# A change to a kernel

A Trainium2 kernel in raw Bass. Each change is traced through the code before it is run; then its result is given, and at the end why.

## The inputs

From the reference program:

~~~python
kernel_name = 'mk_adj_resnorm_d1_adj_r2_44ead8'
_drawn_inputs = setup_inputs
def setup_inputs(seed: int=0):
    np.random.seed(seed)
    _w = jnp.asarray
    def _rec_inputs():
        import jax
        import jax.numpy as jnp
        _gk = jax.random.key(seed)
        x = -1.394e-06 + 0.9999 * jax.random.normal(jax.random.fold_in(_gk, 1), (4096, 256), jnp.float32)
        _a = jax.random.bernoulli(jax.random.fold_in(_gk, 2), 0.000976562, (4096, 4096))
        _a = jnp.logical_or(_a, jnp.swapaxes(_a, -1, -2))
        _a = jnp.logical_or(_a, jnp.eye(4096, dtype=bool))
        adj = _a
        return (x, adj)
    x, adj = _rec_inputs()
    def _L0_gnn_setup():
        import jax, jax.numpy as jnp
        import numpy as np
        import math
        N = 4096
        D_IN = 256
        LOCAL_D = 256
        GLOBAL_D = 256
        key = jax.random.key(seed)
        ks = jax.random.split(key, 16)
        s = 1.0 / math.sqrt(D_IN)
        adj = jax.random.bernoulli(ks[0], 0.01, (N, N))
        adj = adj | jnp.eye(N, dtype=bool)
        return {'adj_matrix': adj, 'x': jax.random.normal(ks[1], (N, D_IN), jnp.float32), 'masked_x': jax.random.normal(ks[2], (N, D_IN), jnp.float32), 'Wlq': jax.random.normal(ks[3], (D_IN, LOCAL_D), jnp.float32) * s, 'Wlk': jax.random.normal(ks[4], (D_IN, LOCAL_D), jnp.float32) * s, 'Wlv': jax.random.normal(ks[5], (D_IN, D_IN), jnp.float32) * s, 'blv': jax.random.normal(ks[6], (D_IN,), jnp.float32) * 0.01, 'Wgq': jax.random.normal(ks[7], (D_IN, GLOBAL_D), jnp.float32) * s, 'Wgk': jax.random.normal(ks[8], (D_IN, GLOBAL_D), jnp.float32) * s, 'Wgv': jax.random.normal(ks[9], (D_IN, D_IN), jnp.float32) * s, 'bgv': jax.random.normal(ks[10], (D_IN,), jnp.float32) * 0.01, 'Wes': jax.random.normal(ks[11], (D_IN, 1), jnp.float32) * s, 'Wev': jax.random.normal(ks[12], (D_IN, D_IN), jnp.float32) * s, 'bev': jax.random.normal(ks[13], (D_IN,), jnp.float32) * 0.01}
    _L0_gnn_all = _L0_gnn_setup()
    _L0_gnn_in = {k: v for k, v in _L0_gnn_all.items() if k in ('masked_x', 'Wlq', 'Wlk', 'Wlv', 'blv', 'Wgq', 'Wgk', 'Wgv', 'bgv', 'Wes', 'Wev', 'bev')}
    del _L0_gnn_all
    return {'x': x, 'adj': adj, 'L0_gnn_masked_x': _L0_gnn_in['masked_x'], 'L0_gnn_Wlq': _L0_gnn_in['Wlq'], 'L0_gnn_Wlk': _L0_gnn_in['Wlk'], 'L0_gnn_Wlv': _L0_gnn_in['Wlv'], 'L0_gnn_blv': _L0_gnn_in['blv'], 'L0_gnn_Wgq': _L0_gnn_in['Wgq'], 'L0_gnn_Wgk': _L0_gnn_in['Wgk'], 'L0_gnn_Wgv': _L0_gnn_in['Wgv'], 'L0_gnn_bgv': _L0_gnn_in['bgv'], 'L0_gnn_Wes': _L0_gnn_in['Wes'], 'L0_gnn_Wev': _L0_gnn_in['Wev'], 'L0_gnn_bev': _L0_gnn_in['bev']}
def setup_inputs(seed=0):
    import zlib
    import numpy as np
    out = dict(_drawn_inputs(seed))
    spreads = {}
    factors = {'L0_gnn_blv': 8.0,
     'L0_gnn_Wgq': 8.0,
     'L0_gnn_Wgk': 8.0,
     'L0_gnn_Wgv': 50.544,
     'L0_gnn_bgv': 64.0,
     'L0_gnn_bev': 64.0}
    for name, (base, spread) in spreads.items():
        noise = np.random.default_rng([zlib.crc32(name.encode()), seed]).standard_normal(out[name].shape)
        drawn = base * np.exp(spread * noise) if base else spread * noise
        out[name] = jnp.asarray(drawn.astype(out[name].dtype))
    for name, factor in factors.items():
        out[name] = (out[name] * factor).astype(out[name].dtype)
    return out
~~~

## The kernel

This version passes the check below. Parts that the changes do not touch are left out, as marked.

~~~python
import concourse.bass as bass
from concourse import mybir
from concourse.alu_op_type import AluOpType as ALU
from contextlib import ExitStack
FP32 = mybir.dt.float32
F32R = mybir.dt.float32r
U8 = mybir.dt.uint8
ACT = mybir.ActivationFunctionType
AX = mybir.AxisListType.X
P = 128
N = 4096
D = 256
DC = D // P
KT = N // P
QB = 256
NB = N // QB
QT = QB // P
GK = 4
GW = GK * QB
GB = KT // GK
RING = 11
NG = NB * GB
VW = D + 2
EW = D + 2
ES = 2
EO = D + 4
OW = D + 1
LAG_EXP = 9
LAG_PV = 10
LW = 512
NL = N // LW
SCALE = 1.0 / 16.0
MASKED = -1e9
SQ = 32
NQ = P // SQ
EPS = 1e-5
def held_apart(eng, count, passed):
    if not isinstance(count, int):
        eng.sem_inc(passed, 1)
def build(nc, x, xT, mxT, mx, mask, w, out):
    ctx = ExitStack()
    with ctx:
        def sb(name, shape, dt, to=ctx):
            return to.enter_context(nc.sbuf_tensor(name, shape, dt))
        def pb(name, shape, to=ctx):
            return to.enter_context(nc.psum_tensor(name, shape, FP32))
        def sem(name):
            return ctx.enter_context(nc.semaphore(name))
        q_dram = nc.dram_tensor("queries", (NB, P, DC, QB), FP32, kind="Internal").ap()
        e_dram = nc.dram_tensor("self_values", (NB, P, QT, EO), FP32, kind="Internal").ap()
        rows_dram = nc.dram_tensor("biased_rows", (2, P, QT, D), FP32, kind="Internal").ap()
# ... lines 52 to 72 left out
def prologue(nc, sb, pb, sem, xT, mxT, w, mask, q_dram, e_dram, k_hi, k_lo, v_hi, v_lo, g_val, blv, one, consts,
             q_raw, q_in, mask_in, q_loaded, q_hi_done, q_split, mask_loaded):
    WARM = 3
    XS = 4
    AHEAD = 2
    own = ExitStack()
    with own:
        stage = sb("stage", [P, XS, DC, LW], FP32, own)
# ... lines 81 to 103 left out
        m_ps = pb("m_ps", [P, DC, D], own)
        g_ps = pb("g_ps", [P, 512], own)
        e_ps = pb("e_ps", [P, 2, 512], own)
        wlv_in, blv_in = sem("wlv_in"), sem("blv_in")
        lqk_in, global_in, self_in = sem("lqk_in"), sem("global_in"), sem("self_in")
        LB = LW // QB
        x_staged = [sem(f"x_staged_{n}") for n in range(XS)]
        first_staged = [sem(f"first_staged_half_{n}") for n in range(4)]
        bias_moved, second_low = sem("bias_moved"), sem("second_low")
        first_high, second_high, third_low = sem("first_high"), sem("second_high"), sem("third_low")
        m_staged = [sem("m_staged_even"), sem("m_staged_odd")]
        tidy = sem("tidy")
        wlv_split, wev_split = sem("wlv_split"), sem("wev_split")
        mm_made, mm_hi_done, mm_split = sem("mm_made"), sem("mm_hi_done"), sem("mm_split")
        key_hi, first_low, key_lo = sem("key_hi"), sem("first_low"), sem("key_lo")
# ... lines 119 to 128 left out
        LT = LW // P
        HL = NL // 2
        def pieces(eng, body):
            body(0, 0)
            body(1, 1)
            with eng.Fori(1, HL) as u:
                body(2 * u, 0)
                body(2 * u + 1, 1)
        def place(k):
            return 2 * (k % 2) + k // 2
        def made_values(i, k):
            return v_ps[:, i % 3, place(k)] if i % 3 < 2 else e_ps[:, k % 2, D * (k // 2):D * (k // 2 + 1)]
        def in_places(i):
            if i % 3 == 2:
                return e_ps[:].rearrange("p m (n d) -> p n m d", d=D)
            return v_ps[:, i % 3].rearrange("p (m n) d -> p n m d", m=2)
        def in_pairs(a):
            return a.rearrange("p (n m) d -> p n m d", m=2)
        def inner(i):
            return not isinstance(i, int) or i >= 0
        def prologue_sync(sp):
# ... lines 150 to 152 left out
            def wide(name):
                return w[name].rearrange("(a n) -> a n", a=1).broadcast_to([P, D])
            def square(name):
                return w[name].rearrange(rows, p=P)
            for n in range(4):
                half = slice(QB * (n % 2), QB * (n % 2 + 1))
                sp.dma_start(stage[:, n // 2, :, half], xs[:, n // 2, :, half]).then_inc(first_staged[n], 16)
            weights = {3: [(wlq[:], square("WlqT"), lqk_in), (wlk[:], square("WlkT"), lqk_in)],
                       4: [(wgk[:], square("Wgk"), global_in), (wgq[:], square("WgqT"), global_in)],
                       5: [(wgv[:], square("Wgv"), global_in), (wev[:, :, ES:EW], square("Wev"), self_in)],
                       6: [(wev[:, 0, 0:1], w["Wes"][0:P, :], self_in), (wev[:, 1, 0:1], w["Wes"][P:D, :], self_in)],
                       7: [(bgv[:], wide("bgv"), global_in), (bev[:, ES:EW], wide("bev"), self_in), (blv[:], wide("blv"), blv_in)]}
            for i in range(2, NL):
                if i == XS:
                    sp.wait_ge(first_low, 2)
                    sp.wait_ge(v_made, 1)
                if i == XS + 1:
# ... lines 170 to 172 left out
                if i > XS + 1:
                    sp.wait_ge(key_lo, i - XS - 1)
                sp.dma_start(stage[:, i % XS], xs[:, i]).then_inc(x_staged[i % XS], 16)
                for to, array, done in weights.get(i, []):
                    sp.dma_start(to, array).then_inc(done, 16)
            def load_m(i, h):
                if inner(i - 2):
                    sp.wait_ge(m_lo_done, i - 1)
                    held_apart(sp, i, sp_aside)
                else:
                    sp.wait_ge(key_lo, NL - XS + h - 1)
                sp.dma_start(stage[:, h], ms[:, bass.ds(i, 1)].squeeze(1)).then_inc(m_staged[h], 16)
            def store(i):
                for n in range(2):
                    sp.wait_ge(q_taken, DC * i + n + 1)
                    held_apart(sp, i, sp_aside)
                    sp.dma_start(q_dram[bass.ds(LB * i, LB), :, n].rearrange("b p n -> p b n"),
                                 q_out[:, n].rearrange("p (b n) -> p b n", n=QB)).then_inc(q_stored[n], 16)
                    sp.wait_ge(e_done, LT * i + QT * (n + 1))
                    held_apart(sp, i, sp_aside)
                    sp.dma_start(e_dram[bass.ds(LB * i + n, 1)].squeeze(0), e_out[:, QT * n:QT * (n + 1)]).then_inc(e_stored[n], 16)
# ... lines 194 to 205 left out
                store(i)
        def prologue_scalar(act):
            rows = "(c p) n -> p c n"
            act.dma_start(wlv[:], w["Wlv"].rearrange(rows, p=P)).then_inc(wlv_in, 16)
            def keys_high(i):
                act.wait_ge(x_staged[i % XS], 16 * (i // XS + (i % XS > 1)))
                for c in range(DC):
                    nc.scalar.activation(k_hi[:, c, LW * i:LW * (i + 1)], stage[:, i % XS, c], ACT.Copy,
                                         accum_out=x_sum[:, c, i:i + 1]).then_inc(key_hi, 1)
            def values_high(i):
                act.wait_ge(v_made, i + 1)
                nc.scalar.activation(in_pairs(v_hi[:, LT * i:LT * (i + 1), 0:D]), in_places(i), ACT.Copy).then_inc(v_hi_done, 1)
            def half_high(i, n, done):
                act.wait_ge(first_staged[2 * i + n], 16)
                for c in range(DC):
                    nc.scalar.activation(k_hi[:, c, LW * i + QB * n:LW * i + QB * (n + 1)], stage[:, i, c, QB * n:QB * (n + 1)], ACT.Copy,
                                         accum_out=x_sum[:, c, i + NL * n:i + NL * n + 1]).then_inc(done, 1)
            act.wait_ge(wlv_in, 16)
            nc.scalar.activation(wlv_hi[:], wlv[:], ACT.Copy).then_inc(wlv_split, 1)
            half_high(0, 1, first_high)
            half_high(1, 0, second_high)
# ... lines 227 to 231 left out
            act.wait_ge(mm_made, 1)
            nc.scalar.activation(mm_hi[:], m_ps[:], ACT.Copy, scale=SCALE).then_inc(mm_hi_done, 1)
            for i in range(NL - AHEAD, NL - 1):
                values_high(i)
            def rows_high(i, h):
                act.wait_ge(m_staged[h], 8 * (i - h) + 16)
                if inner(i - 2):
                    act.wait_ge(e_made, LT * (i - 1))
                nc.scalar.activation(m_hi[h][:], stage[:, h], ACT.Copy).then_inc(m_hi_done, 1)
            def take_queries(i, c, before=True):
                act.wait_ge(q_made, DC * i + c + 1)
                if before:
                    act.wait_ge(q_stored[c], 16 * i)
                nc.scalar.activation(q_out[:, c], q_ps[:, c], ACT.Copy).then_inc(q_taken, 1)
            rows_high(0, 0)
            act.wait_ge(g_score_in, 1)
            act.wait_ge(self_in, 64)
            nc.scalar.activation(wev_hi[:], wev[:], ACT.Copy).then_inc(wev_split, 1)
            values_high(NL - 1)
            act.wait_ge(g_val_made, 1)
# ... lines 252 to 263 left out
            act.wait_ge(q_loaded, 16)
            nc.scalar.activation(q_in[:, 0, 0], q_raw[:], ACT.Copy).then_inc(q_hi_done, 1)
            for c in range(DC):
                take_queries(NL - 1, c)
        def prologue_gpsimd(pool):
            nc.gpsimd.memset(one[:], 1.0).then_inc(tidy, 1)
            nc.gpsimd.memset(consts[:], -0.5).then_inc(tidy, 1)
            nc.gpsimd.memset(bev[:, 0:ES], 0.0).then_inc(tidy, 1)
            nc.gpsimd.memset(e_out[:, :, EW:EO], 1.0).then_inc(tidy, 1)
            nc.gpsimd.memset(g_val[:, D:OW], 1.0).then_inc(tidy, 1)
        def prologue_vector(dve):
            nc.vector.memset(zeros[:], 0.0).then_inc(zeros_made, 1)
            dve.wait_ge(tidy, 5)
            nc.vector.tensor_copy(v_hi[:, :, D:VW], one[:, 0:2].unsqueeze(1).broadcast_to([P, KT, 2])).then_inc(tidy, 1)
            dve.wait_ge(wlv_in, 16)
            dve.wait_ge(wlv_split, 1)
            nc.vector.tensor_tensor(wlv_lo[:], wlv[:], wlv_hi[:], ALU.subtract).then_inc(wlv_split, 1)
            def half_low(i, n, high, count, done):
                half = slice(QB * n, QB * (n + 1))
                at = slice(LW * i + QB * n, LW * i + QB * (n + 1))
                dve.wait_ge(high, count)
                nc.vector.tensor_tensor(k_lo[:, :, at], stage[:, i, :, half], k_hi[:, :, at], ALU.subtract).then_inc(done, 1)
            half_low(0, 1, first_high, DC, first_low)
            half_low(1, 0, second_high, DC, second_low)
            half_low(0, 0, first_high, 2 * DC, first_low)
            half_low(1, 1, second_high, 2 * DC, second_low)
            def keys_low(i):
                at = slice(LW * i, LW * (i + 1))
                if i == 2:
                    for c, done in ((0, third_low), (1, key_lo)):
                        dve.wait_ge(key_hi, DC * (i - 2) + c + 1)
                        nc.vector.tensor_tensor(k_lo[:, c, at], stage[:, i, c], k_hi[:, c, at], ALU.subtract).then_inc(done, 1)
                    return
                dve.wait_ge(key_hi, DC * (i - 1))
                nc.vector.tensor_tensor(k_lo[:, :, at], stage[:, i % XS], k_hi[:, :, at], ALU.subtract).then_inc(key_lo, 1)
            def values_low(i):
                dve.wait_ge(v_hi_done, i + 1)
                at = slice(LT * i, LT * (i + 1))
                nc.vector.tensor_tensor(in_pairs(v_lo[:, at]), in_places(i), in_pairs(v_hi[:, at, 0:D]), ALU.subtract).then_inc(v_lo_done, 1)
            def rows_low(i, h):
                dve.wait_ge(m_hi_done, i + 1)
                if inner(i - 2):
                    dve.wait_ge(e_made, LT * (i - 1))
                nc.vector.tensor_tensor(m_lo[h][:], stage[:, h], m_hi[h][:], ALU.subtract).then_inc(m_lo_done, 1)
            for i in range(2, NL - 1):
                keys_low(i)
# ... lines 310 to 340 left out
            def self_bias(i, before=True):
                for t in range(LT):
                    dve.wait_ge(e_made, LT * i + t + 1)
                    if before and t % QT == 0:
                        dve.wait_ge(e_stored[t // QT], 16 * i)
                    nc.vector.tensor_tensor(e_out[:, t, 0:EW], e_ps[:, t % 2, 0:EW], bev[:], ALU.add).then_inc(e_done, 1)
# ... lines 347 to 358 left out
        def prologue_tensor(pe):
            def product(out, hi, lo, rhs_hi, rhs_lo):
                steps = [(c, a, b) for c in range(DC) for a, b in ((hi, rhs_hi), (hi, rhs_lo), (lo, rhs_hi))]
                for n, (c, a, b) in enumerate(steps):
                    last = nc.tensor.matmul(out, a(c), b(c), start=(n == 0), stop=(n == len(steps) - 1))
                return last
            def first_values():
                pe.wait_ge(first_staged[0], 16)
                pe.wait_ge(wlv_in, 16)
                for k in range(LT // 2):
                    for c in range(DC):
                        nc.tensor.matmul(made_values(0, k), stage[:, 0, c, P * k:P * (k + 1)], wlv[:, c],
                                         start=(c == 0), stop=(c == DC - 1))
                passes = [(k_hi, wlv_hi, wlv_split, 1), (k_hi, wlv_lo, wlv_split, 2), (k_lo, wlv_hi, first_low, 1)]
                pe.wait_ge(first_high, DC)
                for n, (keys, weights, done, count) in enumerate(passes):
                    pe.wait_ge(done, count)
                    for k in range(LT // 2, LT):
                        at = slice(k * P, (k + 1) * P)
                        for c in range(DC):
                            last = nc.tensor.matmul(made_values(0, k), keys[:, c, at], weights[:, c],
                                                    start=(n == 0 and c == 0), stop=(n == 2 and c == DC - 1))
                last.then_inc(v_made, 1)
            def values(i, tiles):
# ... lines 383 to 387 left out
                    if i > 2:
                        pe.wait_ge(v_lo_done, i - 2)
                for k in tiles:
                    if i == 1 and k % (LT // 2) == 0:
                        pe.wait_ge(second_low, 2 * k // LT + 1)
                    at = slice((LT * i + k) * P, (LT * i + k + 1) * P)
                    last = product(made_values(i, k), lambda c: k_hi[:, c, at], lambda c: k_lo[:, c, at],
# ... lines 395 to 431 left out
            def queries(i, h, j):
                if j == 0:
                    pe.wait_ge(m_hi_done, i + 1)
                    pe.wait_ge(m_lo_done, i + 1)
                if inner(i - 1):
                    pe.wait_ge(q_taken, DC * (i - 1) + j + 1)
                at = slice(P * j, P * (j + 1))
                product(q_ps[:, j], lambda c: mm_hi[:, c, at], lambda c: mm_lo[:, c, at],
                        lambda c: m_hi[h][:, c], lambda c: m_lo[h][:, c]).then_inc(q_made, 1)
            def self_values(i, h, t):
                at = slice(P * t, P * (t + 1))
                if inner(i - 1) or t >= 2:
                    pe.wait_ge(e_done, LT * i + t - 1)
                product(e_ps[:, t % 2, 0:EW], lambda c: m_hi[h][:, c, at], lambda c: m_lo[h][:, c, at],
                        lambda c: wev_hi[:, c], lambda c: wev_lo[:, c]).then_inc(e_made, 1)
            def body(i, h):
                for j in range(DC):
                    queries(i, h, j)
                    if inner(i - 1):
                        for t in range(2 * j, 2 * j + 2):
                            self_values(i, h, t)
                if not inner(i - 1):
                    pe.wait_ge(wev_split, 2)
                    for t in range(LT):
                        self_values(i, h, t)
# ... lines 457 to 461 left out
def attention(nc, sb, pb, sem, x, mx, mask, out, q_dram, e_dram, rows_dram, k_hi, k_lo, v_hi, v_lo, g_val, blv, one, consts,
              q_raw, q_in, end_rows_in, mask_in, q_loaded, q_hi_done, q_split, mask_loaded, first, last_stores, m_lo_done, q_taken, e_done):
    with ExitStack() as early:
        ring = sb("ring", [P, RING, GW], FP32, early)
    p_lo = sb("p_lo", [P, RING, GW], F32R)
    p_hi = sb("p_hi", [P, 2, GW], F32R)
    top = sb("top", [P, GW], FP32)
# ... lines 469 to 492 left out
    scores_ready, pv_done = sem("scores_ready"), sem("pv_done")
    slot_filled, masked, shifted = sem("slot_filled"), sem("masked"), sem("shifted")
    top_steps, max_found, max_spread = sem("top_steps"), sem("max_found"), sem("max_spread")
    top_turned, quads_made, quads_moved, peak_moved = sem("top_turned"), sem("quads_made"), sem("quads_moved"), sem("peak_moved")
    exp_done, hi_ready = sem("exp_done"), sem("hi_ready")
# ... lines 498 to 507 left out
    ahead_loaded, ahead_biased, ahead_stored = sem("ahead_loaded"), sem("ahead_biased"), sem("ahead_stored")
    end_steps, end_rstd_made, end_rows, end_stored = sem("end_steps"), sem("end_rstd_made"), sem("end_rows"), sem("end_stored")
    FREE_EARLY = 4
    TOPS = GB + 2
    STAT = 2 * QT
    LB = NB - 1
    HALVED = (0, GB * LB)
    HW = GW // 2
    halves = [slice(0, HW), slice(HW, GW)]
    END_HIGH = 7
    END_SELF = (NG - LAG_PV - 1) % RING
    def first_of(t, n):
        return (t - n) // GB if t >= n and (t - n) % GB == 0 and (t - n) // GB < NB else None
    x_end, mx_end = end_rows_in[:, 0], end_rows_in[:, 1]
    e_end = ring[:, END_SELF, 0:QT * EO].rearrange("p (t d) -> p t d", d=EO)
    sum_end = top[:, 0:QT * OW].rearrange("p (t d) -> p t d", d=OW)
    def high(g):
        return p_hi[:, g % 2] if g < NG - 2 else p_lo[:, (g - END_HIGH) % RING]
    def own_values(e):
        return e_in if e < LB else e_end
    def sums(e, t):
        return o_ps[:, t] if e < LB else s_ps[:, 0, 512 * t:512 * (t + 1)]
    rows = "(b t p) d -> b p t d"
    x_rows, mx_rows, out_rows = (a.rearrange(rows, t=QT, p=P) for a in (x, mx, out))
    block = nc.Block()
    with block:
        @block.sync
        def _(sp):
            first["sync"](sp)
            def mask_group(g):
                if g < NG:
                    b, j = divmod(g, GB)
                    sp.wait_ge(masked, g - 1)
                    sp.dma_start(mask_in[:, g % 2], mask[b, j // 2][:, GW * (j % 2):GW * (j % 2 + 1)]).then_inc(mask_loaded[g % 2], 16)
            def rows_in(e):
                if e > 0:
                    sp.wait_ge(merged, QT * e)
                sp.dma_start(mx_in[:], mx_rows[e] if e < LB - 1 else rows_dram[0]).then_inc(mx_loaded, 16)
            def x_in(e):
                if e > 0:
                    sp.wait_ge(y_stored, 16 * e)
                sp.dma_start(y_rows[:], x_rows[e] if e < LB - 1 else rows_dram[1]).then_inc(x_loaded, 16)
            def end_in():
                sp.wait_ge(pv_done, NG - LAG_PV)
                sp.dma_start(e_end, e_dram[LB]).then_inc(end_self_loaded, 16)
            def end_rows_loads():
                sp.wait_ge(scores_ready, GB * LB)
                sp.dma_start(x_end, x_rows[LB]).then_inc(end_loaded, 16)
                sp.dma_start(mx_end, mx_rows[LB]).then_inc(end_loaded, 16)
            for b in range(NB + 2):
# ... lines 558 to 581 left out
                    sp.dma_start(e_in[:], e_dram[b - 1]).then_inc(e_loaded, 16)
                mask_group(GB * b + 5)
                if b == 1:
                    sp.wait_ge(ahead_biased, 2)
                    sp.dma_start(rows_dram[0], mx_in[:]).then_inc(ahead_stored, 16)
                    sp.dma_start(rows_dram[1], y_rows[:]).then_inc(ahead_stored, 16)
                    mask_group(GB * b + 6)
                    sp.wait_ge(ahead_stored, 32)
                if 0 <= b - 1 < LB:
                    rows_in(b - 1)
                for j in range(7 if b == 1 else 6, GB + 2):
                    mask_group(GB * b + j)
            for t in range(QT):
                sp.wait_ge(end_rows, t + 1)
# ... lines 596 to 653 left out
            def weigh_all(p):
                if p in HALVED:
                    weigh(p, 0, GK // 2)
                    weigh(p, GK // 2, GK).then_inc(pv_done, 1)
                else:
                    weigh(p, 0, GK).then_inc(pv_done, 1)
# ... lines 660 to 673 left out
        def _(dve):
            first["vector"](dve)
            def mask_scores(g):
                j = g % GB
                dve.wait_ge(scores_ready, g + 1)
                dve.wait_ge(slot_filled, g + 1)
                dve.wait_ge(mask_loaded[g % 2], 16 * (g // 2 + 1))
                nc.vector.copy_predicated(ring[:, g % RING], mask_in[:, g % 2],
                                          s_ps[:, j % 2]).then_inc(masked, 1)
            def running_max(g):
                c, i = divmod(g, GB)
                dve.wait_ge(masked, g + 1)
                if g == 1:
                    for done, count in last_stores:
                        dve.wait_ge(done, count)
                if i == 1:
                    nc.vector.tensor_tensor(top[:], ring[:, (g - 1) % RING], ring[:, g % RING], ALU.max).then_inc(top_steps, 1)
                else:
                    dve.wait_ge(top_steps, TOPS * c + i - 1)
                    nc.vector.tensor_tensor(top[:], top[:], ring[:, g % RING], ALU.max).then_inc(top_steps, 1)
            def fold_early(c):
                dve.wait_ge(top_steps, TOPS * c + GB - 2)
                nc.vector.tensor_tensor(top[:, 0:2 * QB], top[:, 0:2 * QB], top[:, 2 * QB:4 * QB],
                                        ALU.max).then_inc(top_steps, 1)
            def fold_max(c):
                g = GB * (c + 1) - 1
                dve.wait_ge(masked, g + 1)
                for n in range(2):
                    dve.wait_ge(top_steps, TOPS * c + GB - 1 + n)
                    nc.vector.tensor_tensor(top[:, 0:2 * QB], top[:, 0:2 * QB], ring[:, g % RING, halves[n]],
                                            ALU.max).then_inc(top_steps, 1)
                dve.wait_ge(top_steps, TOPS * c + GB + 1)
                nc.vector.tensor_tensor(top[:, 0:QB], top[:, 0:QB], top[:, QB:2 * QB], ALU.max).then_inc(top_steps, 1)
            def find_max(c):
                dve.wait_ge(top_steps, TOPS * (c + 1))
                nc.vector.transpose(top[:, QB:2 * QB], top[:, 0:QB]).then_inc(top_turned, 1)
                dve.wait_ge(top_turned, c + 1)
                nc.vector.tensor_reduce(quads[:, 0], top[:, QB:2 * QB].rearrange("p (b k) -> p b k", k=SQ),
                                        AX, ALU.max).then_inc(quads_made, 1)
                dve.wait_ge(quads_made, c + 1)
                for a in range(1, NQ):
                    nc.vector.tensor_reduce(quads[0:SQ, a], quads[SQ * a:SQ * (a + 1), 0].unsqueeze(2), AX, ALU.max).then_inc(quads_moved, 1)
                dve.wait_ge(quads_moved, (NQ - 1) * (c + 1))
                nc.vector.tensor_reduce(peak[0:SQ], quads[0:SQ].rearrange("p a b -> p b a"), AX, ALU.max).then_inc(max_found, 1)
                dve.wait_ge(max_found, c + 1)
                for a in range(1, NQ):
                    nc.vector.tensor_reduce(peak[SQ * a:SQ * (a + 1)], peak[0:SQ].unsqueeze(2), AX, ALU.max).then_inc(peak_moved, 1)
            def spread_max(c):
                dve.wait_ge(peak_moved, (NQ - 1) * (c + 1))
                if c > 1:
                    dve.wait_ge(shifted, GB * (c - 1))
                nc.vector.transpose(spread[:, QB * (c % 2):QB * (c % 2 + 1)].rearrange("p (b k) -> p b k", k=SQ),
                                    peak[:].unsqueeze(2).broadcast_to([P, QB // SQ, SQ])).then_inc(max_spread, 1)
            def shift_columns(g, at, done):
                s = ring[:, g % RING, at].rearrange("p (k q) -> p k q", q=QB)
                m = spread[:, QB * (g // GB % 2):QB * (g // GB % 2 + 1)].unsqueeze(1).broadcast_to([P, (at.stop - at.start) // QB, QB])
                nc.vector.tensor_tensor(s, s, m, ALU.subtract).then_inc(done, 1)
            def shift_scores(g):
                c, i = divmod(g, GB)
                if i == 0:
                    dve.wait_ge(max_spread, c + 1)
                if g in HALVED:
                    shift_columns(g, halves[0], half_shifted)
                    shift_columns(g, halves[1], shifted)
                else:
                    shift_columns(g, slice(0, GW), shifted)
            def low_columns(g, at, done):
                nc.vector.tensor_tensor(p_lo[:, g % RING, at], ring[:, g % RING, at], high(g)[:, at],
                                        ALU.subtract).then_inc(done, 1)
            def low_parts(g):
                if g in HALVED:
                    dve.wait_ge(half_hi_ready, HALVED.index(g) + 1)
                    dve.wait_ge(half_exp_done, HALVED.index(g) + 1)
                    low_columns(g, halves[0], half_lo_ready)
                    dve.wait_ge(hi_ready, g + 1)
                    dve.wait_ge(exp_done, g + 1)
                    low_columns(g, halves[1], lo_ready[g % 2])
                else:
                    dve.wait_ge(hi_ready, g + 1)
                    dve.wait_ge(exp_done, g + 1)
                    low_columns(g, slice(0, GW), lo_ready[g % 2])
# ... lines 755 to 768 left out
            def base(e, tiles=range(QT)):
                for t in tiles:
                    dve.wait_ge(self_made, QT * e + t + 1)
                    own = own_values(e)[:, t, ES:ES + OW]
                    nc.vector.scalar_tensor_tensor(own, g_val[:], part_w[:, e % 2, t, 2:3], own,
                                                   ALU.mult, ALU.add).then_inc(base_made, 1)
            def add_part(c):
                dve.wait_ge(part_taken, QT * (c + 1))
                dve.wait_ge(base_made, QT * (c + 1))
                nc.vector.tensor_tensor(total[:], total[:], e_in[:, :, ES:ES + OW], ALU.add).then_inc(part_added, 1)
            def add_bias(e):
                dve.wait_ge(part_added, e + 1)
                for t in range(QT):
                    nc.vector.scalar_tensor_tensor(total[:, t, 0:D], blv[:], total[:, t, D:OW], total[:, t, 0:D],
                                                   ALU.mult, ALU.add).then_inc(bias_added, 1)
            def bias_rows(to, op):
                dve.wait_ge(end_loaded, 32)
                nc.vector.tensor_tensor(to, to, blv[:].unsqueeze(1).broadcast_to([P, QT, D]), op).then_inc(biased, 1)
            def bias_ahead():
                dve.wait_ge(ahead_loaded, 32)
                wide = blv[:].unsqueeze(1).broadcast_to([P, QT, D])
                nc.vector.tensor_tensor(mx_in[:], mx_in[:], wide, ALU.subtract).then_inc(ahead_biased, 1)
                nc.vector.tensor_tensor(y_rows[:], y_rows[:], wide, ALU.add).then_inc(ahead_biased, 1)
            def merge(e):
                dve.wait_ge(part_added, e + 1)
                nc.vector.reciprocal(rden[:], total[:, :, D]).then_inc(rden_made, 1)
                if e < LB - 1:
                    dve.wait_ge(bias_added, QT * (e + 1))
                dve.wait_ge(rden_made, e + 1)
                dve.wait_ge(mx_loaded, 16 * (e + 1))
                for t in range(QT):
                    nc.vector.scalar_tensor_tensor(total[:, t, 0:D], total[:, t, 0:D], rden[:, t:t + 1], mx_in[:, t],
                                                   ALU.mult, ALU.max).then_inc(merged, 1)
            def add_rows(e):
                dve.wait_ge(merged, QT * (e + 1))
                dve.wait_ge(x_loaded, 16 * (e + 1))
                nc.vector.tensor_tensor(total[:, :, 0:D], total[:, :, 0:D], y_rows[:], ALU.add).then_inc(y_ready, 1)
            def moments(e):
                dve.wait_ge(y_ready, e + 1)
                for t in range(QT):
                    nc.vector.bn_stats(stats[:, t], total[:, t, 0:D]).then_inc(stat_steps, 1)
                dve.wait_ge(stat_steps, STAT * e + QT)
                if e > 0:
                    dve.wait_ge(rstd_steps, 2 * e)
                for t in range(QT):
                    nc.vector.bn_aggr(mean_var[:, t], stats[:, t]).then_inc(stat_steps, 1)
            def norm_shift(e):
                dve.wait_ge(stat_steps, STAT * (e + 1))
                dve.wait_ge(rstd_steps, 2 * (e + 1))
                if e > 0:
                    dve.wait_ge(normed, QT * e)
                nc.vector.scalar_tensor_tensor(shift[:], mean_var[:, :, 0], -1.0, rstd[:], ALU.mult, ALU.mult).then_inc(shift_ready, 1)
            def finish_sums(t):
# ... lines 822 to 831 left out
                nc.vector.scalar_tensor_tensor(y, y, end_rden[:, t:t + 1], mx_end[:, t],
                                               ALU.mult, ALU.max).then_inc(end_steps, 1)
                dve.wait_ge(end_steps, n + 3)
                nc.vector.tensor_tensor(y, y, x_end[:, t], ALU.add).then_inc(end_steps, 1)
# ... lines 836 to 841 left out
            def finish_rows():
                for t in range(QT):
                    dve.wait_ge(end_rstd_made, t + 1)
                    nc.vector.tensor_scalar(x_end[:, t], sum_end[:, t, 0:D], end_moments[:, t, 0:1], end_rstd[:, t:t + 1],
                                            ALU.subtract, ALU.mult).then_inc(end_rows, 1)
            for t in range(NG):
                i = t % GB
                if GB <= t < LAG_PV + 2:
                    continue
                if i == GB - 1 and t > 2 * GB:
                    shift_scores(t - GB)
                if i == GB - 1:
                    fold_early(t // GB)
                mask_scores(t)
                if i == GB - 1:
                    fold_max(t // GB)
                    if t == GB - 1:
                        mask_scores(GB)
                    find_max(t // GB)
                if LAG_PV + 2 <= t < 2 * GB - 1:
                    shift_scores(t - GB + 1)
# ... lines 863 to 882 left out
                    low_parts(t - LAG_EXP)
                if 0 < i < GB - 1:
                    running_max(t)
                if t == GB + 4:
                    bias_ahead()
                if (e := first_of(t, GB + 9)) is not None:
                    base(e)
# ... lines 890 to 932 left out
        def _(act):
            first["scalar"](act)
            def queries_high(b):
                act.wait_ge(q_loaded, 16 * (b + 1))
                if b > 1:
                    act.wait_ge(scores_ready, GB * (b - 1))
                nc.scalar.activation(q_in[:, b % 2, 0], q_raw[:], ACT.Copy).then_inc(q_hi_done, 1)
            def halved_exponentials(g):
                n = HALVED.index(g)
                s, hi = ring[:, g % RING], p_hi[:, g % 2]
                act.wait_ge(half_shifted, n + 1)
                if g > 1:
                    act.wait_ge(pv_done, g - 1)
                nc.scalar.activation(hi[:, halves[0]], s[:, halves[0]], ACT.Exp).then_inc(half_hi_ready, 1)
                nc.scalar.activation(s[:, halves[0]], s[:, halves[0]], ACT.Exp).then_inc(half_exp_done, 1)
                act.wait_ge(shifted, g + 1)
                nc.scalar.activation(hi[:, halves[1]], s[:, halves[1]], ACT.Exp).then_inc(hi_ready, 1)
                nc.scalar.activation(s[:, halves[1]], s[:, halves[1]], ACT.Exp).then_inc(exp_done, 1)
            def part_weights(e):
                act.wait_ge(negmax_made, e + 1)
                if e > 1:
                    act.wait_ge(base_made, QT * (e - 1))
                    act.wait_ge(part_taken, QT * (e - 1))
                for t in range(QT):
                    nc.scalar.activation(part_w[:, e % 2, t], tops[:, e % 2, t], ACT.Exp,
                                         bias=neg_max[:, t:t + 1]).then_inc(part_w_ready, 1)
            def self_part(e):
                act.wait_ge(part_w_ready, QT * (e + 1))
                for t in range(QT):
                    own = own_values(e)[:, t, ES:ES + OW]
                    nc.scalar.activation(own, own, ACT.Copy, scale=part_w[:, e % 2, t, 1:2]).then_inc(self_made, 1)
            def exponentials(g):
                act.wait_ge(shifted, g + 1)
                if g > 1:
                    act.wait_ge(pv_done, g - 1 if g < NG - 2 else g - END_HIGH + 1)
                nc.scalar.activation(high(g), ring[:, g % RING], ACT.Exp).then_inc(hi_ready, 1)
                nc.scalar.activation(ring[:, g % RING], ring[:, g % RING], ACT.Exp).then_inc(exp_done, 1)
                if g == GB * LB + 4:
                    part_weights(LB)
                if g == GB * LB + 5:
                    self_part(LB)
            def take_part(c):
                act.wait_ge(pv_done, GB * (c + 1))
                act.wait_ge(part_w_ready, QT * (c + 1))
                if c > 0:
                    act.wait_ge(normed, QT * c)
                for t in range(QT):
                    nc.scalar.activation(total[:, t], o_ps[:, t, 0:OW], ACT.Copy,
                                         scale=part_w[:, c % 2, t, 0:1]).then_inc(part_taken, 1)
            def normalise(e):
                act.wait_ge(shift_ready, e + 1)
                for t in range(QT):
                    nc.scalar.activation(y_rows[:, t], total[:, t, 0:D], ACT.Identity, bias=shift[:, t:t + 1],
                                         scale=rstd[:, t:t + 1]).then_inc(normed, 1)
# ... lines 987 to 1007 left out
        def _(pool):
            first["gpsimd"](pool)
            def fill(slot):
                nc.gpsimd.memset(ring[:, slot], MASKED).then_inc(slot_filled, 1)
            def queries_low(b):
                pool.wait_ge(q_hi_done, b + 1)
                nc.gpsimd.tensor_tensor(q_in[:, b % 2, 1], q_raw[:], q_in[:, b % 2, 0], ALU.subtract).then_inc(q_split, 1)
            def low_parts(g):
                pool.wait_ge(hi_ready, g + 1)
                pool.wait_ge(exp_done, g + 1)
                nc.gpsimd.tensor_tensor(p_lo[:, g % RING], ring[:, g % RING], p_hi[:, g % 2], ALU.subtract).then_inc(lo_ready[g % 2], 1)
            def refill(g):
                if g + RING < NG:
                    pool.wait_ge(pv_done, g + 1)
                    fill(g % RING)
            def inverse_std(e):
                pool.wait_ge(stat_steps, STAT * (e + 1))
                if e > 0:
                    pool.wait_ge(normed, QT * e)
                nc.gpsimd.tensor_scalar(var_eps[:], mean_var[:, :, 1], EPS, 1.0, ALU.add, ALU.mult).then_inc(rstd_steps, 1)
                pool.wait_ge(rstd_steps, 2 * e + 1)
                nc.gpsimd.tensor_tensor(rstd[:], var_eps[:], consts[:, 0:2], ALU.pow).then_inc(rstd_steps, 1)
            pool.wait_ge(m_lo_done, NL)
            for slot in range(FREE_EARLY):
                fill(slot)
            pool.wait_ge(e_done, NL * LW // P)
            for done, count in last_stores:
                pool.wait_ge(done, count)
            for slot in range(FREE_EARLY, RING):
                fill(slot)
# ... lines 1038 to 1046 left out
            for g in range(GB * LB + 2, GB * LB + 6, 2):
                pool.wait_ge(lo_ready[0], g // 2)
                low_parts(g)
            inverse_std(LB - 1)
# ... lines 1051 to 1053 left out
def kernel(**inputs):
# ... lines 1055 to 1059 left out
    def given(name, a):
        a = np.ascontiguousarray(a)
        arrays["in_" + name] = a
        return nc.dram_tensor("in_" + name, a.shape, mybir.dt.from_np(a.dtype), kind="ExternalInput").ap()
# ... lines 1064 to 1073 left out
    out = nc.dram_tensor("result", (N, D), FP32, kind="ExternalOutput").ap()
# ... lines 1075 to 1078 left out
~~~

## The check

Each version is built for the chip and then run in the instruction-level simulator with its race detector on. The run must end, and the outputs must be finite and agree with the reference within bounds. A version can fail by a data race, a semaphore race, a deadlock, NaN or inf, wrong values, a read of memory that it has not written, or a refusal by the build. The simulator fills memory that was never written with NaN and refuses most reads of bytes that still belong to an earlier tile.

## Change 1, to the kernel above

~~~diff
--- before.py
+++ after.py
@@ -104,13 +104,14 @@
         m_ps = pb("m_ps", [P, DC, D], own)
         g_ps = pb("g_ps", [P, 512], own)
         e_ps = pb("e_ps", [P, 2, 512], own)
-        wlv_in, blv_in = sem("wlv_in"), sem("blv_in")
+        wlv_in, blv_in = [sem(f"wlv_in_{c}") for c in range(DC)], sem("blv_in")
         lqk_in, global_in, self_in = sem("lqk_in"), sem("global_in"), sem("self_in")
         LB = LW // QB
         x_staged = [sem(f"x_staged_{n}") for n in range(XS)]
         first_staged = [sem(f"first_staged_half_{n}") for n in range(4)]
         bias_moved, second_low = sem("bias_moved"), sem("second_low")
         first_high, second_high, third_low = sem("first_high"), sem("second_high"), sem("third_low")
+        half_in = [sem(f"half_in_{c}") for c in range(DC)]
         m_staged = [sem("m_staged_even"), sem("m_staged_odd")]
         tidy = sem("tidy")
         wlv_split, wev_split = sem("wlv_split"), sem("wev_split")
@@ -154,7 +155,9 @@
                 return w[name].rearrange("(a n) -> a n", a=1).broadcast_to([P, D])
             def square(name):
                 return w[name].rearrange(rows, p=P)
-            for n in range(4):
+            for c in range(DC):
+                sp.dma_start(stage[:, 0, c, 0:QB], xs[:, 0, c, 0:QB]).then_inc(half_in[c], 16)
+            for n in range(1, 4):
                 half = slice(QB * (n % 2), QB * (n % 2 + 1))
                 sp.dma_start(stage[:, n // 2, :, half], xs[:, n // 2, :, half]).then_inc(first_staged[n], 16)
             weights = {3: [(wlq[:], square("WlqT"), lqk_in), (wlk[:], square("WlkT"), lqk_in)],
@@ -206,7 +209,8 @@
                 store(i)
         def prologue_scalar(act):
             rows = "(c p) n -> p c n"
-            act.dma_start(wlv[:], w["Wlv"].rearrange(rows, p=P)).then_inc(wlv_in, 16)
+            for c in range(DC):
+                act.dma_start(wlv[:, c], w["Wlv"].rearrange(rows, p=P)[:, c]).then_inc(wlv_in[c], 16)
             def keys_high(i):
                 act.wait_ge(x_staged[i % XS], 16 * (i // XS + (i % XS > 1)))
                 for c in range(DC):
@@ -216,11 +220,15 @@
                 act.wait_ge(v_made, i + 1)
                 nc.scalar.activation(in_pairs(v_hi[:, LT * i:LT * (i + 1), 0:D]), in_places(i), ACT.Copy).then_inc(v_hi_done, 1)
             def half_high(i, n, done):
-                act.wait_ge(first_staged[2 * i + n], 16)
+                if i + n > 0:
+                    act.wait_ge(first_staged[2 * i + n], 16)
                 for c in range(DC):
+                    if i + n == 0:
+                        act.wait_ge(half_in[c], 16)
                     nc.scalar.activation(k_hi[:, c, LW * i + QB * n:LW * i + QB * (n + 1)], stage[:, i, c, QB * n:QB * (n + 1)], ACT.Copy,
                                          accum_out=x_sum[:, c, i + NL * n:i + NL * n + 1]).then_inc(done, 1)
-            act.wait_ge(wlv_in, 16)
+            for c in range(DC):
+                act.wait_ge(wlv_in[c], 16)
             nc.scalar.activation(wlv_hi[:], wlv[:], ACT.Copy).then_inc(wlv_split, 1)
             half_high(0, 1, first_high)
             half_high(1, 0, second_high)
@@ -275,7 +283,8 @@
             nc.vector.memset(zeros[:], 0.0).then_inc(zeros_made, 1)
             dve.wait_ge(tidy, 5)
             nc.vector.tensor_copy(v_hi[:, :, D:VW], one[:, 0:2].unsqueeze(1).broadcast_to([P, KT, 2])).then_inc(tidy, 1)
-            dve.wait_ge(wlv_in, 16)
+            for c in range(DC):
+                dve.wait_ge(wlv_in[c], 16)
             dve.wait_ge(wlv_split, 1)
             nc.vector.tensor_tensor(wlv_lo[:], wlv[:], wlv_hi[:], ALU.subtract).then_inc(wlv_split, 1)
             def half_low(i, n, high, count, done):
@@ -363,10 +372,10 @@
                     last = nc.tensor.matmul(out, a(c), b(c), start=(n == 0), stop=(n == len(steps) - 1))
                 return last
             def first_values():
-                pe.wait_ge(first_staged[0], 16)
-                pe.wait_ge(wlv_in, 16)
-                for k in range(LT // 2):
-                    for c in range(DC):
+                for c in range(DC):
+                    pe.wait_ge(half_in[c], 16)
+                    pe.wait_ge(wlv_in[c], 16)
+                    for k in range(LT // 2):
                         nc.tensor.matmul(made_values(0, k), stage[:, 0, c, P * k:P * (k + 1)], wlv[:, c],
                                          start=(c == 0), stop=(c == DC - 1))
                 passes = [(k_hi, wlv_hi, wlv_split, 1), (k_hi, wlv_lo, wlv_split, 2), (k_lo, wlv_hi, first_low, 1)]
@@ -388,6 +397,8 @@
                     if i > 2:
                         pe.wait_ge(v_lo_done, i - 2)
                 for k in tiles:
+                    if i == 0 and k == LT // 2:
+                        pe.wait_ge(first_low, 2)
                     if i == 1 and k % (LT // 2) == 0:
                         pe.wait_ge(second_low, 2 * k // LT + 1)
                     at = slice((LT * i + k) * P, (LT * i + k + 1) * P)
@@ -508,10 +519,10 @@
     ahead_loaded, ahead_biased, ahead_stored = sem("ahead_loaded"), sem("ahead_biased"), sem("ahead_stored")
     end_steps, end_rstd_made, end_rows, end_stored = sem("end_steps"), sem("end_rstd_made"), sem("end_rows"), sem("end_stored")
     FREE_EARLY = 4
-    TOPS = GB + 2
     STAT = 2 * QT
     LB = NB - 1
     HALVED = (0, GB * LB)
+    HIGH_FIRST = (1, GB * LB + 1)
     HW = GW // 2
     halves = [slice(0, HW), slice(HW, GW)]
     END_HIGH = 7
@@ -521,6 +532,8 @@
     x_end, mx_end = end_rows_in[:, 0], end_rows_in[:, 1]
     e_end = ring[:, END_SELF, 0:QT * EO].rearrange("p (t d) -> p t d", d=EO)
     sum_end = top[:, 0:QT * OW].rearrange("p (t d) -> p t d", d=OW)
+    def first_top(c):
+        return (GB + 1) * c + (c > 0)
     def high(g):
         return p_hi[:, g % 2] if g < NG - 2 else p_lo[:, (g - END_HIGH) % RING]
     def own_values(e):
@@ -582,14 +595,16 @@
                     sp.dma_start(e_in[:], e_dram[b - 1]).then_inc(e_loaded, 16)
                 mask_group(GB * b + 5)
                 if b == 1:
+                    mask_group(GB * b + 6)
+                    mask_group(GB * b + 7)
                     sp.wait_ge(ahead_biased, 2)
                     sp.dma_start(rows_dram[0], mx_in[:]).then_inc(ahead_stored, 16)
                     sp.dma_start(rows_dram[1], y_rows[:]).then_inc(ahead_stored, 16)
-                    mask_group(GB * b + 6)
+                    mask_group(GB * b + 8)
                     sp.wait_ge(ahead_stored, 32)
                 if 0 <= b - 1 < LB:
                     rows_in(b - 1)
-                for j in range(7 if b == 1 else 6, GB + 2):
+                for j in range(9 if b == 1 else 6, GB + 2):
                     mask_group(GB * b + j)
             for t in range(QT):
                 sp.wait_ge(end_rows, t + 1)
@@ -689,23 +704,28 @@
                 if i == 1:
                     nc.vector.tensor_tensor(top[:], ring[:, (g - 1) % RING], ring[:, g % RING], ALU.max).then_inc(top_steps, 1)
                 else:
-                    dve.wait_ge(top_steps, TOPS * c + i - 1)
+                    dve.wait_ge(top_steps, first_top(c) + i - 1)
                     nc.vector.tensor_tensor(top[:], top[:], ring[:, g % RING], ALU.max).then_inc(top_steps, 1)
             def fold_early(c):
-                dve.wait_ge(top_steps, TOPS * c + GB - 2)
+                dve.wait_ge(top_steps, first_top(c) + GB - 2)
                 nc.vector.tensor_tensor(top[:, 0:2 * QB], top[:, 0:2 * QB], top[:, 2 * QB:4 * QB],
                                         ALU.max).then_inc(top_steps, 1)
-            def fold_max(c):
+            def fold_last(c):
                 g = GB * (c + 1) - 1
                 dve.wait_ge(masked, g + 1)
                 for n in range(2):
-                    dve.wait_ge(top_steps, TOPS * c + GB - 1 + n)
+                    dve.wait_ge(top_steps, first_top(c) + GB - 1 + n)
                     nc.vector.tensor_tensor(top[:, 0:2 * QB], top[:, 0:2 * QB], ring[:, g % RING, halves[n]],
                                             ALU.max).then_inc(top_steps, 1)
-                dve.wait_ge(top_steps, TOPS * c + GB + 1)
+            def fold_max(c):
+                dve.wait_ge(top_steps, first_top(c) + GB - 1)
+                nc.vector.tensor_tensor(top[:, 0:2 * QB], top[:, 0:2 * QB], top[:, 2 * QB:4 * QB],
+                                        ALU.max).then_inc(top_steps, 1)
+            def fold_rest(c):
+                dve.wait_ge(top_steps, first_top(c + 1) - 1)
                 nc.vector.tensor_tensor(top[:, 0:QB], top[:, 0:QB], top[:, QB:2 * QB], ALU.max).then_inc(top_steps, 1)
             def find_max(c):
-                dve.wait_ge(top_steps, TOPS * (c + 1))
+                dve.wait_ge(top_steps, first_top(c + 1))
                 nc.vector.transpose(top[:, QB:2 * QB], top[:, 0:QB]).then_inc(top_turned, 1)
                 dve.wait_ge(top_turned, c + 1)
                 nc.vector.tensor_reduce(quads[:, 0], top[:, QB:2 * QB].rearrange("p (b k) -> p b k", k=SQ),
@@ -850,13 +870,18 @@
                     continue
                 if i == GB - 1 and t > 2 * GB:
                     shift_scores(t - GB)
+                if t == GB - 1:
+                    fold_early(0)
+                mask_scores(t)
+                if t == GB - 1:
+                    fold_last(0)
+                    fold_rest(0)
+                    mask_scores(GB)
+                elif i == GB - 1:
+                    running_max(t)
+                    fold_max(t // GB)
+                    fold_rest(t // GB)
                 if i == GB - 1:
-                    fold_early(t // GB)
-                mask_scores(t)
-                if i == GB - 1:
-                    fold_max(t // GB)
-                    if t == GB - 1:
-                        mask_scores(GB)
                     find_max(t // GB)
                 if LAG_PV + 2 <= t < 2 * GB - 1:
                     shift_scores(t - GB + 1)
@@ -883,7 +908,7 @@
                     low_parts(t - LAG_EXP)
                 if 0 < i < GB - 1:
                     running_max(t)
-                if t == GB + 4:
+                if t == GB + 6:
                     bias_ahead()
                 if (e := first_of(t, GB + 9)) is not None:
                     base(e)
@@ -963,14 +988,21 @@
                     nc.scalar.activation(own, own, ACT.Copy, scale=part_w[:, e % 2, t, 1:2]).then_inc(self_made, 1)
             def exponentials(g):
                 act.wait_ge(shifted, g + 1)
-                if g > 1:
-                    act.wait_ge(pv_done, g - 1 if g < NG - 2 else g - END_HIGH + 1)
-                nc.scalar.activation(high(g), ring[:, g % RING], ACT.Exp).then_inc(hi_ready, 1)
+                if g in HIGH_FIRST:
+                    if g > 1:
+                        act.wait_ge(pv_done, g - 1)
+                    nc.scalar.activation(high(g), ring[:, g % RING], ACT.Exp).then_inc(hi_ready, 1)
+                    nc.scalar.activation(ring[:, g % RING], ring[:, g % RING], ACT.Exp).then_inc(exp_done, 1)
+                    return
                 nc.scalar.activation(ring[:, g % RING], ring[:, g % RING], ACT.Exp).then_inc(exp_done, 1)
                 if g == GB * LB + 4:
                     part_weights(LB)
                 if g == GB * LB + 5:
                     self_part(LB)
+                act.wait_ge(exp_done, g + 1)
+                if g > 1:
+                    act.wait_ge(pv_done, g - 1 if g < NG - 2 else g - END_HIGH + 1)
+                nc.scalar.activation(high(g), ring[:, g % RING], ACT.Copy).then_inc(hi_ready, 1)
             def take_part(c):
                 act.wait_ge(pv_done, GB * (c + 1))
                 act.wait_ge(part_w_ready, QT * (c + 1))
@@ -1014,7 +1046,6 @@
                 nc.gpsimd.tensor_tensor(q_in[:, b % 2, 1], q_raw[:], q_in[:, b % 2, 0], ALU.subtract).then_inc(q_split, 1)
             def low_parts(g):
                 pool.wait_ge(hi_ready, g + 1)
-                pool.wait_ge(exp_done, g + 1)
                 nc.gpsimd.tensor_tensor(p_lo[:, g % RING], ring[:, g % RING], p_hi[:, g % 2], ALU.subtract).then_inc(lo_ready[g % 2], 1)
             def refill(g):
                 if g + RING < NG:
~~~

### Trace

1. The diff, in order.
 - Names: `wlv_in` becomes two semaphores and `half_in` adds two.
 - `prologue_sync`: the first half block of `stage[:, 0]` arrives as two DMAs, one per c.
 - `prologue_scalar`: `wlv` is loaded in two DMAs; `half_high` waits on `half_in[c]` for block 0, half 0.
 - `prologue_vector`: waits for both `wlv_in`.
 - `first_values`: c becomes the outer loop, k the inner one. `values` gains a wait on `first_low`.
 - Constants: `TOPS` goes, `first_top` and `HIGH_FIRST` come.
 - Sync in `attention`: masks 14, 15, 16 move around the ahead stores.
 - Vector: the fold is split into `fold_last`, `fold_max` and `fold_rest`; `bias_ahead` moves from t=12 to t=14.
 - Scalar: `exponentials` does the in-place Exp first, then a Copy into `high(g)`.
 - GpSimd: `low_parts` loses its `exp_done` wait.

2. Split loads. `half_in[c]` and `wlv_in[c]` each get one DMA with 16, so a wait for 16 is the full count of one transfer. No two in-flight DMAs share either semaphore. `first_staged[0]` has no incrementer now. Its printed waiters were `half_high(0, 0)`, which now takes the `i + n == 0` branch, and `first_values`, rewritten. `wlv` readers: the scalar Copy waits for both, the vector subtract waits for both plus `wlv_split`, the PE waits for part c. `half_low(0, 0)` reads the stage after `first_high` 4, which follows both `half_in` waits on ScalarE. Slot 0 is reused at i=4 after `first_low` 2 and `v_made` 1, together after every reader. Unprinted lines could name the old semaphore, but nothing shown does.

3. Do two open groups now share a PSUM bank? New order: (c0,k0), (c0,k1), (c1,k0), (c1,k1). `place(0)`=0 and `place(1)`=2*(1%2)+0=2. Each place is D=256 fp32 = 1 KiB, so with the four places of one i contiguous, places 0 and 1 fill one 2 KiB bank and 2 and 3 the next. Thus k0 and k1 are in different banks. The Trainium skill's PSUM page says a first matmul clears written bits over its whole bank, so start on k1 leaves k0's bits alone. Later k=2 (place 1) starts in k0's bank, but group k0 has ended by then; its data stays. Sums are right.

4. The new wait in `values`: `first_low` reaches 2 from `half_low(0,1)` and `half_low(0,0)`, neither of which waits on the PE. It can be met, and if `values(0, ...)` is never called it is inert.

5. `top_steps` counts, GB=8. Block 0: `running_max` for i=1..6 gives 6, `fold_early(0)` waits 6 and gives 7, `fold_last(0)` waits 7 then 8 and gives 9, `fold_rest(0)` waits `first_top(1)-1` = 9 and gives 10. `first_top(1)` = 9+1 = 10, as `find_max(0)` asks. Block 1: i=1 gives 11; i=2 waits 10+1=11; i=7 waits 16 after six steps and gives 17; `fold_max(1)` waits 10+7=17 and gives 18; `fold_rest(1)` waits 19-1=18 and gives 19; `find_max(1)` waits 19. Block 15: `first_top(15)`=136, `first_top(16)`=145, nine steps. All agree.

6. Is block c≥1 missing or repeating a group? `running_max(t)` at i=7 is called once in the new branch; the later call has `0 < i < GB - 1`. It waits `masked` t+1, raised by the `mask_scores(t)` just before. Columns 512:1024 are folded by `fold_max` after the last group, and 256:512 by `fold_rest`. For t=8..11 the loop continues; groups 9..11 are handled in lines left out, through the same function. The maximum is the same value. `ring` slot 15 is shifted only at t=23, after this read.

7. Sync at b=1. `mask_group(14)` waits `masked` 13, `mask_group(15)` waits 14: raised by the mask work of groups 12 and 13, before t=14's `bias_ahead`. Then `ahead_biased` 2: the vector engine at t=14 needs mask 14, already issued, then biases. `mask_group(16)` waits 15, raised by `mask_scores(14)`. `ahead_stored` 32 waits only on the stores. `mask_group(17)` waits 16, from `mask_scores(15)`, whose mask was issued before the stores. `range(9, 10)` gives exactly 17, so 13, 14, 15, 16, 17 are each loaded once. With the old place of mask 14, after the `ahead_biased` wait, the later `bias_ahead` would have locked; both moves came together. The parity buffers stay guarded: mask 15 is issued after `mask_scores(13)` consumed `mask_loaded[1]`.

8. Ahead rows: both stores still wait for both bias steps, and `rows_in(0)` overwrites `mx_in` only after `ahead_stored` 32. `x_in` calls are left out, but their place relative to that wait is unchanged. The first merge needs `part_added`, whose `base(0)` is at t=17, so the vector engine does not consume the late load at t≤14.

9. `exponentials`, e.g. g=50. Exp rewrites `ring[:, 6]` after `shifted` 51; that slot's earlier readers are vector work before the shift. The Copy waits `exp_done` 51. Each g raises `exp_done` once, halved ones with their second half, so 51 means this Exp. The Copy then waits `pv_done` 49, meaning group 48 left `p_hi[:, 0]`. g=126: `high` is `p_lo` slot 119%11=9, wait `pv_done` 120, group 119 weighed. Same guards as before. The Copy rounds exp to F32R, the same high part; low = exp - high holds.

10. GpSimd `low_parts` without `exp_done`. For an ordinary g, `hi_ready` comes from the Copy, issued after the Exp completed: Exp, `exp_done`, Copy, `hi_ready`, GpSimd is a full chain. For g=1 and g=121 `hi_ready` comes before the second Exp, so a GpSimd low part there would race. The printed loop gives g=122 and 124, and `wait_ge(lo_ready[0], g // 2)` = 61 counts evens 0..120. The vector `low_parts` keeps both waits. The other GpSimd calls are in lines left out; only even groups have printed evidence, and halved groups 0 and 120 cannot use this path since vector code handles `HALVED`.

11. Refill of a slot waits `pv_done` g+1. Weighing needs the low part, which needs `hi_ready`, so the Copy's read of the ring has ended. For g=1 the vector low part also waited `exp_done`. No overwrite race.

12. Does `part_weights(LB)`, now between Exp 124 and Copy 124, make a cycle? It waits `negmax_made` 16, `base_made` 28, `part_taken` 28. `base(13)` is at t=121. `part_taken` comes from this same queue earlier. A cycle needs `negmax_made` 16 to stand behind `hi_ready` 125. Low part 124 is on GpSimd, and the vector engine's low part 125 had to follow `negmax_made` 16 already, because Exp 125 followed `part_weights`. `row_max` and the PE order are left out, so a PE path cannot be excluded, but nothing printed forms one. `self_part(LB)` at 125 waits only on `part_w_ready` 32, from the step before.

13. Weighing. Counts, banks and mask order close with numbers. The riskiest new access is the GpSimd read of `ring[:, g % RING]` without `exp_done`; it is closed by `act.wait_ge(exp_done, g + 1)` ahead of the Copy that raises `hi_ready`, with groups 1 and 121 odd. Remaining doubt lies in the unprinted call lists. The forecast is a pass.

Verdict before the run: it passes the check (chance of passing: 84 in 100).

### Result

The version passed the check.

## Why change 1 passed

A near version failed with a semaphore race:

~~~text
SemaphoreRace: PE (I-641) waits for semaphore $114 first_staged_half_0 >= 16, which can be met by SP (I-52) (incremented it to 16) and also by SP (I-53) (incremented it to 32): on hardware the wait may pass after either.
~~~

From that version to this one (the hunks that bear on the fault; one other is left out):

~~~diff
--- before.py
+++ after.py
@@ -105,5 +105,5 @@
         g_ps = pb("g_ps", [P, 512], own)
         e_ps = pb("e_ps", [P, 2, 512], own)
-        wlv_in, blv_in = sem("wlv_in"), sem("blv_in")
+        wlv_in, blv_in = [sem(f"wlv_in_{c}") for c in range(DC)], sem("blv_in")
         lqk_in, global_in, self_in = sem("lqk_in"), sem("global_in"), sem("self_in")
         LB = LW // QB
@@ -112,4 +112,5 @@
         bias_moved, second_low = sem("bias_moved"), sem("second_low")
         first_high, second_high, third_low = sem("first_high"), sem("second_high"), sem("third_low")
+        half_in = [sem(f"half_in_{c}") for c in range(DC)]
         m_staged = [sem("m_staged_even"), sem("m_staged_odd")]
         tidy = sem("tidy")
@@ -155,11 +156,9 @@
             def square(name):
                 return w[name].rearrange(rows, p=P)
-            for n in range(4):
+            for c in range(DC):
+                sp.dma_start(stage[:, 0, c, 0:QB], xs[:, 0, c, 0:QB]).then_inc(half_in[c], 16)
+            for n in range(1, 4):
                 half = slice(QB * (n % 2), QB * (n % 2 + 1))
-                if n == 0:
-                    for c in range(DC):
-                        sp.dma_start(stage[:, 0, c, half], xs[:, 0, c, half]).then_inc(first_staged[0], 16)
-                else:
-                    sp.dma_start(stage[:, n // 2, :, half], xs[:, n // 2, :, half]).then_inc(first_staged[n], 16)
+                sp.dma_start(stage[:, n // 2, :, half], xs[:, n // 2, :, half]).then_inc(first_staged[n], 16)
             weights = {3: [(wlq[:], square("WlqT"), lqk_in), (wlk[:], square("WlkT"), lqk_in)],
                        4: [(wgk[:], square("Wgk"), global_in), (wgq[:], square("WgqT"), global_in)],
@@ -212,5 +211,5 @@
             rows = "(c p) n -> p c n"
             for c in range(DC):
-                act.dma_start(wlv[:, c], w["Wlv"].rearrange(rows, p=P)[:, c]).then_inc(wlv_in, 16)
+                act.dma_start(wlv[:, c], w["Wlv"].rearrange(rows, p=P)[:, c]).then_inc(wlv_in[c], 16)
             def keys_high(i):
                 act.wait_ge(x_staged[i % XS], 16 * (i // XS + (i % XS > 1)))
@@ -222,9 +221,13 @@
                 nc.scalar.activation(in_pairs(v_hi[:, LT * i:LT * (i + 1), 0:D]), in_places(i), ACT.Copy).then_inc(v_hi_done, 1)
             def half_high(i, n, done):
-                act.wait_ge(first_staged[2 * i + n], 16 if 2 * i + n else 16 * DC)
+                if i + n > 0:
+                    act.wait_ge(first_staged[2 * i + n], 16)
                 for c in range(DC):
+                    if i + n == 0:
+                        act.wait_ge(half_in[c], 16)
                     nc.scalar.activation(k_hi[:, c, LW * i + QB * n:LW * i + QB * (n + 1)], stage[:, i, c, QB * n:QB * (n + 1)], ACT.Copy,
                                          accum_out=x_sum[:, c, i + NL * n:i + NL * n + 1]).then_inc(done, 1)
-            act.wait_ge(wlv_in, 16 * DC)
+            for c in range(DC):
+                act.wait_ge(wlv_in[c], 16)
             nc.scalar.activation(wlv_hi[:], wlv[:], ACT.Copy).then_inc(wlv_split, 1)
             half_high(0, 1, first_high)
@@ -281,5 +284,6 @@
             dve.wait_ge(tidy, 5)
             nc.vector.tensor_copy(v_hi[:, :, D:VW], one[:, 0:2].unsqueeze(1).broadcast_to([P, KT, 2])).then_inc(tidy, 1)
-            dve.wait_ge(wlv_in, 16 * DC)
+            for c in range(DC):
+                dve.wait_ge(wlv_in[c], 16)
             dve.wait_ge(wlv_split, 1)
             nc.vector.tensor_tensor(wlv_lo[:], wlv[:], wlv_hi[:], ALU.subtract).then_inc(wlv_split, 1)
@@ -370,6 +374,6 @@
             def first_values():
                 for c in range(DC):
-                    pe.wait_ge(first_staged[0], 16 * (c + 1))
-                    pe.wait_ge(wlv_in, 16 * (c + 1))
+                    pe.wait_ge(half_in[c], 16)
+                    pe.wait_ge(wlv_in[c], 16)
                     for k in range(LT // 2):
                         nc.tensor.matmul(made_values(0, k), stage[:, 0, c, P * k:P * (k + 1)], wlv[:, c],
~~~

The easiest place to break was the split first load. Two DMAs now fill `stage[:, 0, c, 0:QB]`, and the PE starts on part c=0 before part c=1 is in.

The near version put both on `first_staged[0]` and waited `16 * (c + 1)`. Its message says the PE's wait for 16 can be met by SP I-52 (to 16) and also by I-53 (to 32). I-52 and I-53 are likely the two chunk loads.

The deciding rule comes from the Trainium skill's DMA page: engines finish independently, and two DMAs in flight on one semaphore can fill each other's count, so a transfer that is waited for alone needs its own while another is in flight. A wait for 16 therefore would not prove that part 0 had landed.

In the passing version `.then_inc(half_in[c], 16)` gives each transfer its own semaphore, and `pe.wait_ge(half_in[c], 16)` is the full count of one DMA. `wlv_in[c]` does the same for the weights. The near version shared `wlv_in` in the same way, likely a second race that its message does not name. ScalarE waits for `half_in[c]` before each c of block 0, half 0. Both ScalarE and VectorE wait for both `wlv_in` parts before touching all of `wlv`.

The simulator pass does not show what a chip does; that is not run.

The trace in hindsight. Step 2 decided it: "No two in-flight DMAs share either semaphore". It closes the exact pair of the near version's message, though step 13 ranked another access as riskiest.

Step 6 is false in "`ring` slot 15": `RING` is 11, so group 15 sits in slot 4; its shift at t=23 is right. `first_top(16)` = 145 in step 5 and `pv_done` 120 for group 126 in step 9 recount correctly.

Steps 10 and 12 left open the unprinted GpSimd calls and the `row_max` and PE order. The pass settles both for the simulator. Step 3 assumed the `v_ps` layout ("with the four places of one i contiguous"), since its declaration is left out.

To carry over. When one DMA is split so that a consumer can start on the first part, check that a part waited for alone has its own semaphore while the others are in flight, and that every reader of the whole waits for all parts; a wait for 16 on a semaphore that parts in flight share does not show which part landed.
